# A change to a kernel

A Trainium2 kernel in raw Bass. Each change is traced through the code before it is run; then its result is given, and at the end why.

## The inputs

The reference program's inputs, by name, type and shape:

~~~text
L0_attn_x: float32 [2, 1024, 256]
L0_attn_Wq: float32 [256, 256]
L0_attn_Wk: float32 [256, 256]
L0_attn_Wv: float32 [256, 256]
L0_attn_Wo: float32 [256, 256]
L0_ffn_w_gate_up: float32 [2048, 256]
L0_ffn_w_down: float32 [256, 1024]
L1_attn_Wq: float32 [2048, 256]
L1_attn_Wk: float32 [512, 256]
L1_attn_Wv: float32 [512, 256]
L1_attn_Wo: float32 [256, 2048]
L1_attn_Wkc: float32 [32, 128]
L1_attn_Wgslc: float32 [16, 256]
L1_attn_Wgswa: float32 [16, 256]
L1_ffn_w_gate: float32 [1024, 256]
L1_ffn_w_up: float32 [1024, 256]
L1_ffn_w_down: float32 [256, 1024]
L2_attn_W_in: float32 [256, 4640]
L2_attn_b_in: float32 [4640]
L2_attn_conv_w: float32 [2560, 4]
L2_attn_conv_b: float32 [2560]
L2_attn_A_log: float32 [32]
L2_attn_D_param: float32 [32]
L2_attn_dt_bias: float32 [32]
L2_attn_norm_w: float32 [2048]
L2_attn_W_out: float32 [2048, 256]
L2_attn_b_out: float32 [256]
L2_attn_mup_vector: float32 [4640]
L2_ffn_w1: float32 [704, 256]
L2_ffn_w2: float32 [704, 256]
L2_ffn_w3: float32 [256, 704]
L3_attn_Ws: float32 [256, 32]
L3_attn_Wa: float32 [256, 32]
L3_attn_Wo: float32 [256, 256]
L3_attn_bo: float32 [256]
L3_ffn_router_w: float32 [256, 16]
L3_ffn_W1: float32 [16, 256, 512]
L3_ffn_W2: float32 [16, 512, 256]
~~~

## The kernel

This version passes the check below. Parts that the changes do not touch are left out, as marked.

~~~python
import numpy as np
from contextlib import ExitStack
import concourse.bass as bass
from concourse import mybir
F32 = mybir.dt.float32
U32 = mybir.dt.uint32
I32 = mybir.dt.int32
F32R = mybir.dt.float32r
ALU = mybir.AluOpType
ACT = mybir.ActivationFunctionType
AX = mybir.AxisListType
T = 2048
# ... lines 13 to 21 left out
        self.sem, self.base = sem, base
class Waits:
    def __init__(self, engine):
        self.engine, self.had = engine, {}
    def wait_ge(self, signal, n):
        n = n + signal.base if n > 0 else 0
        if n > self.had.get(signal.sem.name, 0):
            self.had[signal.sem.name] = n
            self.engine.wait_ge(signal.sem, n)
class Slots:
    def __init__(self, n):
        self.n, self.at, self.freed = n, -1, [None] * n
    def take(self, name, count):
        self.at = (self.at + 1) % self.n
        before, self.freed[self.at] = self.freed[self.at], (name, count)
        return self.at, before
class Order:
    def __init__(self):
        self.steps, self.count, self.no = [], {}, {}
    def add(self, *step):
        n = self.count.get(step[0], 0)
# ... lines 43 to 51 left out
class Net:
    def __init__(self, nc, ctx, ins, outs):
# ... lines 54 to 68 left out
        self.ident = self.sb(CONST0, 128)
        self.mask = self.sb(CONST0 + 128, 128)
        self.ones = self.sb(CONST0 + 256, 128)
        self.eps = self.sb(CONST0 + 384, 1)
        self.mhalf = self.sb(CONST0 + 388, 4)
# ... lines 74 to 126 left out
class Begin(Stage):
    def __init__(self, net):
        self.net = net
# ... lines 130 to 135 left out
    def pool(self, e, w):
        k = self.net
        e.memset(k.ones, 1.0)
        e.memset(k.eps, 1e-5)
        e.memset(k.mhalf, -0.5)
        e.memset(k.ident, 0.0).then_inc(self.blank.sem, 1)
        e.memset(k.mask, 0.0).then_inc(self.blank.sem, 1)
        w.wait_ge(self.blank, 2)
        e.affine_select(out=k.ident, in_=k.ident, compare_op=ALU.not_equal, fill=1.0, base=0, pattern=[[-1, 128]],
# ... lines 145 to 150 left out
        self.net, self.arrived, self.groups = net, arrived, groups
# ... lines 152 to 156 left out
    def __init__(self, net, name, pairs, more=0):
        self.net, self.pairs, self.after = net, pairs, []
# ... lines 159 to 165 left out
class Norm(Stage):
    def __init__(self, net, XN=None, work=WK0, x=None, inside=False, last=6):
        self.net, self.XN, self.x, self.inside, self.last = net, XN, x, inside, last
# ... lines 169 to 173 left out
        self.mean = net.flag("n_mean", 16)
# ... lines 175 to 185 left out
    def pe_turn(self, e, w, g):
# ... lines 187 to 190 left out
        for i in range(4 * g, 4 * g + 4):
            w.wait_ge(self.xn, i + 1)
            for c in range(2):
                t = e.transpose(self.banks(g)[:, c, (i % 4) * 128:(i % 4) * 128 + 128],
                                self.row(i)[:, c * 128:c * 128 + 128], self.net.ident)
            t.then_inc(self.turned.sem, 1)
    def act_root(self, e, w, g):
        w.wait_ge(self.mean, 4 * g + 4)
        e.activation(self.sd[:, 4 * g:4 * g + 4], self.mv[:, 4 * g:4 * g + 4, 1], ACT.Sqrt,
                     bias=self.net.eps).then_inc(self.root.sem, 1)
    def act_out(self, e, w, g):
        w.wait_ge(self.turned, 4 * g + 4)
        e.activation(self.net.XNT[:, :, g * 512:g * 512 + 512], self.banks(g), ACT.Copy).then_inc(self.out.sem, 1)
    def dve_stats(self, e, w, g):
# ... lines 205 to 209 left out
        for i in range(4 * g, 4 * g + 4):
            w.wait_ge(self.stat, i + 1)
            e.bn_aggr(self.mv[:, i, :], self.st[:, i, :]).then_inc(self.mean.sem, 1)
        if self.inside:
            w.wait_ge(self.mean, 4 * g + 4)
            e.tensor_scalar(self.sd[:, four], self.mv[:, four, 1], 1e-5, None, ALU.add).then_inc(self.add.sem, 1)
    def dve_rows(self, e, w, g):
# ... lines 217 to 221 left out
        w.wait_ge(self.mean, 4 * g + 4)
# ... lines 223 to 227 left out
    def pool_root(self, e, w, g):
        sd = self.sd[:, 4 * g:4 * g + 4]
        w.wait_ge(self.add, g + 1)
        e.tensor_tensor(sd, sd, self.net.mhalf, ALU.pow).then_inc(self.root.sem, 1)
class Ffn(Stage):
    def __init__(self, net, Wgu, Wd, load, norm, work=WK0, side=None, leave=True):
        self.net, self.Wgu, self.Wd, self.load, self.norm, self.side = net, Wgu, Wd, load, norm, side
# ... lines 235 to 254 left out
    def pe(self, e, w):
        PS, XNT = self.net.PS, self.net.XNT
        w.wait_ge(self.load.arrived, self.load.total)
        for step in self.order.steps:
# ... lines 259 to 287 left out
        for step in self.order.steps:
# ... lines 289 to 297 left out
        for step in self.order.steps:
# ... lines 299 to 324 left out
        self.net, self.h = net, heads
# ... lines 326 to 335 left out
        net, h = self.net, self.h
# ... lines 337 to 346 left out
class Heads0(Stage):
    def __init__(self, net):
        self.net = net
# ... lines 350 to 381 left out
    OWN = ("nturn", "warm", "scale", "nroot", "nout", "nstats", "nrows")
    def plan(self, net, ffn, norm, zeros):
# ... lines 384 to 386 left out
        self.pn, self.an, self.dn, self.gn = [{s: i + 1 for i, s in enumerate(s for s in o if s[0] not in self.OWN)}
                                              for o in self.orders]
        ring = Slots(3)
        self.slot = {}
        for step in p:
            if step[0] in ("v", "at"):
                self.slot[step] = ring.take("a", step)
            elif step[0] == "mt":
                self.slot[step] = ring.take("ad", step)
            elif step[0] in ("proj", "s1", "out", "ot"):
                self.slot[step] = ring.take("d", step)
        self.products = net.flag("a_products", len(self.pn))
        self.activations = net.flag("a_activations", len(self.an))
        self.results = net.flag("a_dve_results", len(self.dn))
        self.pooled = net.flag("a_pool_results", len(self.gn))
# ... lines 402 to 405 left out
    def order(self, engine):
# ... lines 407 to 410 left out
        def add(t, *step):
            steps.append((t + lag.get(step[0], 0.0), len(steps), step))
# ... lines 413 to 455 left out
        early = {"pe": [(-4, "nturn", 0), (-3, "nturn", 1), (-1.41, "nturn", 2), (-1.04, "nturn", 3)],
                 "act": [(-6, "warm"), (-5, "nroot", 0), (-4.9, "nroot", 1), (-4.8, "scale"), (-4, "nout", 0), (-3, "nout", 1),
# ... lines 458 to 460 left out
        for t, *step in early.get(engine, ()):
# ... lines 462 to 489 left out
    def take(self, w, key):
        i, before = self.slot[key]
        if before:
            if "a" in before[0]:
                w.wait_ge(self.activations, self.an[before[1]])
            if "d" in before[0]:
                w.wait_ge(self.results, self.dn[before[1]])
        return self.net.PS[:, 5 + i, :]
    def bank(self, key):
        return self.net.PS[:, 5 + self.slot[key][0], :]
# ... lines 500 to 511 left out
    def pe(self, e, w):
        net, PS, XNT, P = self.net, self.net.PS, self.net.XNT, self.products
        for step in self.orders[0]:
# ... lines 515 to 517 left out
            elif kind == "proj":
# ... lines 519 to 525 left out
                o = self.take(w, step)
# ... lines 527 to 529 left out
            elif kind == "v":
# ... lines 531 to 533 left out
                o = self.take(w, step)
# ... lines 535 to 538 left out
            elif kind == "s1":
# ... lines 540 to 545 left out
                o = self.take(w, step)
# ... lines 547 to 549 left out
            elif kind == "mt":
                u = step[1]
                o = self.take(w, step)
                w.wait_ge(self.results, self.dn["max", u])
                for i in range(4):
                    t = e.transpose(o[:, i * 128:i * 128 + 128],
                                    self.M[:, i].rearrange("p h c -> p (h c)").bitcast(F32), net.ident)
# ... lines 557 to 574 left out
            elif kind == "pv":
# ... lines 576 to 580 left out
                else:
                    w.wait_ge(self.pooled, self.gn["s2", u, j, 1])
# ... lines 583 to 590 left out
            elif kind == "ot":
                u = step[1]
                o = self.take(w, step)
                w.wait_ge(self.activations, self.an["o", u])
                for i in range(4):
                    t = e.transpose(o[:, i * 128:i * 128 + 128], self.Os[u % 2][:, i * 128:i * 128 + 128], net.ident)
                t.then_inc(P.sem, 1)
            elif kind == "at":
                _, b, i = step
                o = self.take(w, step)
                w.wait_ge(self.results, self.dn["ot", 8 * b + 7])
                for j in range(2):
                    for k in range(2):
                        c = (2 * j + k) * 128
                        t = e.transpose(o[:, c:c + 128], self.a[:, i + j, k * 128:k * 128 + 128], net.ident)
                t.then_inc(P.sem, 1)
            elif kind == "out":
                _, b, i = step
                o = self.take(w, step)
# ... lines 610 to 615 left out
    def act(self, e, w):
        PS, A = self.net.PS, self.activations
        for step in self.orders[1]:
            kind = step[0]
            if kind == "warm":
                e.activation(self.norm.sd[:, 15:16], self.net.eps, ACT.Sqrt)
# ... lines 622 to 625 left out
            elif kind == "scale":
                w.wait_ge(self.wq.arrived, self.wq.total)
                for i in range(2):
                    e.activation(self.W[0][i], self.W[0][i], ACT.Copy, scale=0.25).then_inc(self.scaled.sem, 1)
            elif kind == "proj":
                _, k, x, tt = step
                w.wait_ge(self.pooled, self.gn["turn", k, x, tt])
                self.wait_kept(w, k)
                e.activation(self.high[x][:, tt * 512:tt * 512 + 512], self.ra[x], ACT.Copy).then_inc(A.sem, 1)
            elif kind == "v":
# ... lines 636 to 640 left out
                e.activation(self.V[:, i, 0:272].rearrange("p (h c) -> p h c", h=16)[:, :, 0:16],
                             self.bank(step)[:, 0:256].rearrange("p (h d) -> p h d", h=16), ACT.Copy).then_inc(A.sem, 1)
            elif kind == "mt":
# ... lines 644 to 646 left out
                for h in range(2):
                    t = e.activation(self.QS[32 * h:32 * h + 2, u // 2 % 2, h, q * 512:q * 512 + 512],
                                     self.bank(step)[32 * h:32 * h + 2, :], ACT.Copy)
                t.then_inc(A.sem, 1)
            elif kind == "s2":
# ... lines 652 to 658 left out
                e.activation(self.PT[j % 2][:, 2 * a:2 * a + 2, c:512], PS[:, 2 * a:2 * a + 2, c:512],
                             ACT.Exp).then_inc(A.sem, 1)
            elif kind == "o":
# ... lines 662 to 665 left out
                e.activation(self.Os[u % 2], PS[:, 4, :], ACT.Copy).then_inc(A.sem, 1)
            elif kind == "at":
# ... lines 668 to 671 left out
                e.activation(self.aT.rearrange("p j k c -> p (j k c)"), self.bank(step), ACT.Copy).then_inc(A.sem, 1)
    def dve(self, e, w):
        D, X = self.results, self.net.X
        for step in self.orders[2]:
# ... lines 676 to 680 left out
            elif kind == "proj":
# ... lines 682 to 685 left out
                if i == 0:
                    if tt or k:
                        before = (k, x, 0) if tt else (k - 1, x, 1)
                        w.wait_ge(self.pooled, self.gn[("proj", *before)])
                        w.wait_ge(self.activations, self.an[("proj", *before)])
                    e.tensor_tensor(self.ra[x], self.bank(step), self.Tc[:, o], ALU.mult).then_inc(D.sem, 1)
                else:
                    if (k, x, tt) != (0, 0, 0):
                        before = (k, 0, tt) if x else (k, 1, 0) if tt else (k - 1, 1, 1)
                        w.wait_ge(self.pooled, self.gn[("turn", *before)])
                    e.tensor_tensor(self.rb, self.bank(step), self.Ts[:, o], ALU.mult).then_inc(D.sem, 1)
            elif kind == "s1":
# ... lines 698 to 702 left out
                o, nm = self.bank(step), self.nm[u % 2][:, r, t, h:h + 1]
# ... lines 704 to 726 left out
            elif kind == "mt":
# ... lines 728 to 730 left out
                for h in range(2, 4):
                    t = e.tensor_copy(self.QS[32 * h:32 * h + 2, u // 2 % 2, h, q * 512:q * 512 + 512],
                                      self.bank(step)[32 * h:32 * h + 2, :])
                t.then_inc(D.sem, 1)
            elif kind == "recip":
# ... lines 736 to 739 left out
                o = self.bank(("ot", u)).rearrange("p (t h c) -> p t h c", t=4, h=4)
                e.reciprocal(self.rc, o[:, :, :, 16]).then_inc(D.sem, 1)
            elif kind == "ot":
                u = step[1]
                b, G, z, q = self.units[u]
                o = self.bank(step).rearrange("p (t h c) -> p t h c", t=4, h=4)
# ... lines 746 to 752 left out
            elif kind == "out":
# ... lines 754 to 756 left out
                e.tensor_tensor(x, x, self.bank(step).rearrange("p (a b) -> p a b", a=2), ALU.add).then_inc(D.sem, 1)
    def pool(self, e, w):
        G = self.pooled
        for step in self.orders[3]:
# ... lines 761 to 766 left out
            elif kind == "proj":
                _, k, x, tt = step
                o = slice(tt * 512, tt * 512 + 512)
                w.wait_ge(G, self.gn["turn", k, x, tt])
# ... lines 771 to 780 left out
    def keep(self, e, w, k, x, tt):
# ... lines 782 to 784 left out
        w.wait_ge(self.pooled, self.gn["proj", k, x, tt])
# ... lines 786 to 834 left out
class Heads1(Stage):
    def __init__(self, net):
        self.net = net
# ... lines 838 to 848 left out
        self.G = sb(WK0 + 13312, 16, 16)
        self.sg = sb(WK0 + 13568, 512)
        work = WK0 + 13568
        self.P = [sb(work + 4096 * i, 4, 1024) for i in range(2)]
        self.PT = [sb(work + 8192 + 512 * i, 512) for i in range(3)]
        self.st = [sb(net.misc + 32 * i, 4, 8) for i in range(2)]
        self.scale = float(np.float32(1.0) / np.sqrt(np.float32(128.0)))
# ... lines 856 to 864 left out
    def plan(self, net, ffn, Wd, before):
        self.ffn, self.Wd, self.before = ffn, Wd, before
        self.units = [(G, qt) for G in range(8) for qt in range(8)]
        p, a, d, g = self.orders = [self.order(k) for k in ("pe", "act", "dve", "pool")]
        self.pn, self.an, self.dn, self.gn = [{s: i + 1 for i, s in enumerate(s for s in o if s[0] not in self.OWN)}
                                              for o in self.orders]
        ring = Slots(3)
        self.slot = {}
        for step in p:
            if step[0] in ("gate", "v", "turn"):
                self.slot[step] = ring.take("a", step)
            elif step[0] == "gturn":
                self.slot[step] = ring.take("d", ("gate",))
            elif step[0] == "proj":
                self.slot[step] = ring.take("d", ("rope",) + step[1:])
            elif step[0] == "out":
                self.slot[step] = ring.take("d", ("sum",) + step[1:])
# ... lines 882 to 885 left out
        self.products = net.flag("b_products", len(self.pn))
        self.activations = net.flag("b_activations", len(self.an))
        self.results = net.flag("b_dve_results", len(self.dn))
        self.pooled = net.flag("b_pool_results", len(self.gn))
        self.selected = net.flag("b_gate_first", 1)
    def order(self, engine):
        steps, lag = [], self.LAG[engine]
        pe, act, dve, pool = (engine == k for k in ("pe", "act", "dve", "pool"))
        def add(t, *step):
            steps.append((t + lag.get(step[0], 0.0), len(steps), step))
# ... lines 896 to 912 left out
        if not pool:
            add(-13.5 if pe else -13 if act else -11.5, "gate")
# ... lines 915 to 925 left out
        for n, (G, qt) in enumerate(self.units):
# ... lines 927 to 947 left out
        for G in range(8):
# ... lines 949 to 969 left out
    def bank(self, key):
        return self.net.PS[:, 4 + self.slot[key][0], :]
    def take(self, w, key):
        before = self.slot[key][1]
        if before:
            if before[0] == "a":
                w.wait_ge(self.activations, self.an[before[1]])
            else:
                w.wait_ge(self.results, self.dn[before[1]])
        return self.bank(key)
# ... lines 980 to 989 left out
    def pe(self, e, w):
        net, PS, XNT, P = self.net, self.net.PS, self.net.XNT, self.products
# ... lines 992 to 995 left out
        for step in self.orders[0]:
# ... lines 997 to 999 left out
            elif kind == "gate":
                o = self.take(w, step)
# ... lines 1002 to 1007 left out
            elif kind == "gturn":
                o = self.take(w, step)
                w.wait_ge(self.activations, self.an["gate",])
                for i in range(4):
                    t = e.transpose(o[:, i * 128:i * 128 + 128], self.sg[:, i * 128:i * 128 + 128], net.ident)
                t.then_inc(P.sem, 1)
            elif kind == "v":
                _, b, i = step
                o = self.take(w, step)
# ... lines 1017 to 1022 left out
            elif kind == "proj":
# ... lines 1024 to 1027 left out
                o = self.take(w, step)
# ... lines 1029 to 1032 left out
            elif kind == "score":
# ... lines 1034 to 1037 left out
                w.wait_ge(self.pooled, self.gn["rope", G, qt // 4, h])
# ... lines 1039 to 1043 left out
            elif kind == "turn":
                _, n, j = step
                p = self.take(w, step)
                w.wait_ge(self.pooled, self.gn["end", n, 2])
                w.wait_ge(self.results, self.dn["end", n, 3])
                for h in range(4):
                    t = e.transpose(p[:, h * 128:h * 128 + 128], self.P[n % 2][:, h, j * 128:j * 128 + 128], net.ident)
# ... lines 1051 to 1060 left out
            elif kind == "out":
                _, G, i = step
                p = self.take(w, step)
# ... lines 1064 to 1070 left out
    def act(self, e, w):
        PS, A = self.net.PS, self.activations
        for step in self.orders[1]:
# ... lines 1074 to 1076 left out
            elif kind == "gate":
                w.wait_ge(self.products, self.pn[step])
                e.activation(self.sg, self.bank(step), ACT.Sigmoid).then_inc(A.sem, 1)
            elif kind == "v":
# ... lines 1081 to 1084 left out
                e.activation(self.V[:, i, :], self.bank(step), ACT.Copy).then_inc(A.sem, 1)
            elif kind == "exp":
# ... lines 1087 to 1093 left out
                else:
                    w.wait_ge(self.results, self.dn["gate",])
                e.activation(self.P[n % 2][:, h, :nk], s[:, :nk], ACT.Exp, bias=st[:, 0, h:h + 1], scale=1.0,
                             accum_out=st[:, 1, h:h + 1]).then_inc(A.sem, 1)
            elif kind == "turn":
                w.wait_ge(self.products, self.pn[step])
                self.wait_turned(w, step)
                e.activation(self.turned(step), self.bank(step), ACT.Copy).then_inc(A.sem, 1)
            elif kind == "o":
# ... lines 1103 to 1107 left out
                e.activation(self.aT[:, :, qt * 128:qt * 128 + 128], PS[:, 7, :].rearrange("p (h q) -> p h q", h=4),
                             ACT.Copy).then_inc(A.sem, 1)
    def dve(self, e, w):
        X, D = self.net.X, self.results
        for step in self.orders[2]:
# ... lines 1113 to 1115 left out
            elif kind == "gate":
                w.wait_ge(self.products, self.pn["gturn",])
                o = self.bank(("gturn",)).rearrange("p (i j c) -> p j i c", i=4, j=4)
# ... lines 1119 to 1122 left out
            elif kind == "rope":
# ... lines 1124 to 1126 left out
                s, i = self.bank(("proj", G, tt, h)), self.part_no[step]
# ... lines 1128 to 1130 left out
                if i > 1:
                    w.wait_ge(self.pooled, self.gn[self.parts[i - 2]])
# ... lines 1133 to 1153 left out
            elif kind == "gated":
# ... lines 1155 to 1159 left out
                if n > 1:
                    if h < 3:
                        w.wait_ge(self.pooled, self.gn["end", n - 2, h])
# ... lines 1163 to 1172 left out
            elif kind == "sum":
# ... lines 1174 to 1176 left out
                e.tensor_tensor(x, x, self.bank(("out", G, i)).rearrange("p (a b) -> p a b", a=2), ALU.add).then_inc(D.sem, 1)
    def pool(self, e, w):
        S = self.pooled
        for step in self.orders[3]:
# ... lines 1181 to 1188 left out
            elif kind == "rope":
                _, G, tt, h = step
                dst = self.Kt[G % 2][:, tt * 512:tt * 512 + 512]
                w.wait_ge(S, self.gn["rotated", G, tt, h])
                e.tensor_scalar(dst, dst, self.scale, 1.0, ALU.mult, ALU.mult).then_inc(S.sem, 1)
# ... lines 1194 to 1204 left out
        self.net = net
# ... lines 1206 to 1221 left out
class Mamba(Stage):
    def __init__(self, net):
        self.net = net
# ... lines 1225 to 1242 left out
        self.sq = [sb(WA0 + 16960 + 512 * i, 512) for i in range(2)]
        self.rs = [sb(EX0 + 1024 + 8 * i, 8) for i in range(2)]
        self.mhalf = sb(EX0 + 1048, 8)
# ... lines 1246 to 1260 left out
class MambaSteps:
    def __init__(self, net, mem):
        self.net, self.m = net, mem
# ... lines 1264 to 1279 left out
    def pe_begin(self, e, w):
        net, m = self.net, self.m
# ... lines 1282 to 1289 left out
        for i in range(4):
            t = e.transpose(net.PS[:, 7, i * 128:i * 128 + 128], self.wide[:, i * 128:i * 128 + 128], net.ident)
        t.then_inc(self.back.sem, 1)
    def pe_piece(self, e, w, n):
        net, j = self.net, n - 14
        if 0 <= j < 4:
# ... lines 1296 to 1298 left out
            for i in range(4):
                t = e.transpose(net.PS[0:32, 6 + j % 2, i * 128:i * 128 + 128], self.W[1][:, j * 4 + i, :], net.ident)
            t.then_inc(self.turned.sem, 1)
    def act_begin(self, e, w):
        w.wait_ge(self.mm, 1)
        e.activation(self.wide, self.net.PS[:, 6, :], ACT.Copy).then_inc(self.held.sem, 1)
    def act_piece(self, e, w, n):
# ... lines 1306 to 1310 left out
        elif n == 13:
            w.wait_ge(self.a_in, 1)
            e.activation(W[1], W[1], ACT.Exp, scale=-1.0).then_inc(self.a.sem, 1)
        elif n in (20, 21):
            w.wait_ge(self.prod, 17)
            for j in (2 * n - 40, 2 * n - 39):
                o = slice(j * 512, j * 512 + 512)
                e.activation(m.R[0:64, o], self.rows[0:64, o], ACT.Copy).then_inc(self.high.sem, 1)
        if 10 <= n < 18:
            w.wait_ge(m.late.arrived, 16)
            for k in (2 * n - 20, 2 * n - 19):
                e.activation(m.Wout[:, k, :], m.Wout[:, k, :], ACT.Copy, scale=m.nw[:, k:k + 1])
    def dve_begin(self, e, w):
        net, m, W, c = self.net, self.m, self.W, self.lin
# ... lines 1325 to 1338 left out
    def dve_piece(self, e, w, n):
        net, m, W, R, c = self.net, self.m, self.W, self.rows, self.chain
# ... lines 1341 to 1368 left out
        elif 15 <= n < 19:
# ... lines 1370 to 1373 left out
            for i in range(4 * j, 4 * j + 4):
                o = slice(i * 128, i * 128 + 128)
                e.tensor_tensor_scan(R[32:64, o], R[0:32, o], net.ones[0:32, :], 1.0, ALU.mult,
# ... lines 1377 to 1380 left out
        elif n in (22, 23):
# ... lines 1382 to 1385 left out
                e.tensor_tensor(m.R[64:128, o], R[0:64, o], m.R[0:64, o], ALU.subtract)
    def pool_begin(self, e, w):
        m, ident = self.m, self.net.ident
        e.memset(m.mhalf, -0.5)
        e.tensor_tensor(m.pair, ident[:, 0:64], ident[:, 64:128], ALU.add)
        for i in range(4):
            e.tensor_copy(m.ident4[:, i * 128:i * 128 + 128], ident)
class MambaScan(Stage):
    N = 32
# ... lines 1395 to 1408 stand in the diff
            "pool": {"root": (17.5, 18.5, 32.7, 33.7)}}
    def __init__(self, net, mem, norm, clear):
        self.net, self.m, self.norm, self.clear = net, mem, norm, clear
        conv, half = self.conv, self.half = [], []
        for q in range(4):
            t = (8 * q, .0) if q == 0 else (8 * q, -1.0)
            conv += [(t, q // 2, 16 + q % 2, 0), (t, q // 2, 18 + q % 2, 1)]
        for u in range(16):
            conv += [((2 * u, 0.0), u // 8, 2 * (u % 8) + s, s) for s in range(2)]
        p, a, d, g = [self.order(k) for k in ("pe", "act", "dve", "pool")]
        self.orders = {"pe": p, "act": a, "dve": d, "pool": g}
        self.raws = [s[1:3] for s in p if s[0] == "raw" and s[3] == 0]
        self.raw = {r: i for i, r in enumerate(self.raws)}
        beside = [k for kinds in self.NORM.values() for k in kinds]
        self.pn, self.an, self.dn, self.gn = [{s: i + 1 for i, s in enumerate(s for s in o if s[0] not in beside)}
                                              for o in (p, a, d, g)]
        ring_a, ring_b = Slots(2), Slots(3)
        self.slot = {}
        for step in p:
            if step[0] in ("raw", "gate", "var", "out"):
                self.slot[step] = ring_a.take("a", ("mean", step[1]) if step[0] == "var" else step)
            elif step[0] in ("bt", "cb"):
                self.slot[step] = ring_b.take("a", step)
            elif step[0] in ("scan", "xd", "cp"):
                self.slot[step] = ring_b.take("d", step)
        self.products = net.flag("m_products", len(self.pn))
        self.activations = net.flag("m_activations", len(self.an))
        self.results = net.flag("m_dve_results", len(self.dn))
        self.pooled = net.flag("m_pool_results", len(self.gn))
        self.crep = [net.flag("m_crep%d" % i, 64 * 16) for i in range(2)]
        self.blank = net.flag("m_blank", 1)
    A, B, S, Y = (0, 1), (2, 3, 4), 7, (5, 6)
    def order(self, engine):
# ... lines 1442 to 1444 left out
        for (n, early), b, i, s in self.conv:
            t = n + early
            if "raw" in at:
                for tt in range(1 if engine == "pool" else 2):
                    add(t + at["raw"][s], "raw", b, i, *([] if engine == "pool" else [tt]))
# ... lines 1450 to 1457 left out
        for n in range(self.N):
            for kind, places in at.items():
                if kind in ("raw", "tap1", "tap2", "tap3", "silu") or (kind == "sel" and n % 2):
# ... lines 1461 to 1464 left out
        for kind, places in self.NORM[engine].items():
# ... lines 1466 to 1481 left out
    def wait_read(self, w):
        for s in range(2):
            w.wait_ge(self.products, self.pn["gate", self.N - 1, s])
# ... lines 1485 to 1487 left out
    def take(self, w, key, banks):
        i, before = self.slot[key]
        if before:
            engine, freed = before
            if engine == "a":
                w.wait_ge(self.activations, self.an[freed])
            else:
                w.wait_ge(self.results, self.dn[freed])
        return self.net.PS[:, banks[i], :]
    def bank(self, key, banks):
        return self.net.PS[:, banks[self.slot[key][0]], :]
    def pe(self, e, w):
        net, m, P = self.net, self.m, self.products
        ident, XNT = net.ident, net.XNT
        S = net.PS[:, self.S, 0:256].rearrange("p (c d) -> p c d", c=4)
        for step in self.orders["pe"]:
# ... lines 1504 to 1506 left out
            if kind == "raw":
                _, b, i, tt = step
                col = 2048 + i * 128
                p = self.take(w, step, self.A)
# ... lines 1511 to 1514 left out
            elif kind == "bt":
                _, q, r = step
                p = self.take(w, step, self.B)
                w.wait_ge(self.activations, self.an["silu", q // 2, 16 + q % 2])
                for c in range(4):
                    t = e.transpose(p[:, c * 128:c * 128 + 128],
                                    m.BC[:, q % 2, r * 512 + c * 128:r * 512 + c * 128 + 128], ident)
                t.then_inc(P.sem, 1)
            elif kind == "scan":
                hh = 4 * g + step[2]
                p = self.take(w, step, self.B)
                e.matmul(p, m.pair[:, hh:hh + 1].broadcast_to([128, 128]), m.R[:, tok], start=True,
                         stop=True).then_inc(P.sem, 1)
            elif kind == "xd":
                p = self.take(w, step, self.B)
                w.wait_ge(self.activations, self.an["silu", b, 2 * g])
                w.wait_ge(self.activations, self.an["silu", b, 2 * g + 1])
                for i in range(4):
                    c = c4 * 512 + (2 * step[2] + i // 2) * 128
                    t = e.transpose(p[:, i * 128:i * 128 + 128], m.XC[g % 2][:, i % 2, c:c + 128], ident)
                t.then_inc(P.sem, 1)
            elif kind == "cp":
                p = self.take(w, step, self.B)
                w.wait_ge(self.pooled, self.gn["sel", n // 2 * 2])
                e.matmul(p, m.sel[g % 2], m.R[:, tok], start=True, stop=True).then_inc(P.sem, 1)
            elif kind == "cb":
                q = slice(32 * (g % 4), 32 * (g % 4) + 32)
                p = self.take(w, step, self.B)
# ... lines 1543 to 1549 left out
            elif kind == "gate":
                col = (2 * g + step[2]) * 128
                p = self.take(w, step, self.A)
# ... lines 1553 to 1568 left out
            elif kind == "within":
                w.wait_ge(self.results, self.dn["cb", n])
                w.wait_ge(self.pooled, self.gn["cb", n])
# ... lines 1572 to 1592 left out
                    v = slice(i * 128, i * 128 + 128)
                    w.wait_ge(self.results, self.dn[("h", n, i - 1) if i else ("h", n - 1, 3)])
                    H = m.H[self.state(n, i - 1) % 4]
                    for h in range(4):
                        q = slice(32 * h, 32 * h + 32)
                        r = slice(64 * (h % 2), 64 * (h % 2) + 64)
                        t = e.matmul(net.PS[r, self.Y[h // 2], v], H[q, :], m.CP[q, o], start=False, stop=True,
                                     skip_group_check=True)
                t.then_inc(P.sem, 1)
            elif kind == "var":
# ... lines 1603 to 1611 stand in the diff
                w.wait_ge(self.pooled, self.gn["gate", n, 1])
                for j in range(2):
                    c = c4 * 512 + (2 * step[2] + j) * 128
                    for k in range(2):
                        t = e.matmul(p[:, j * 256:j * 256 + 256], m.Y[:, k, c:c + 128], m.Wout[:, 2 * g + k, :],
                                     start=(k == 0), stop=(k == 1))
                t.then_inc(P.sem, 1)
            elif kind == "turn":
                w.wait_ge(self.results, self.dn["end", self.N - 1, 1])
                w.wait_ge(self.results, self.dn["h", self.N - 1, 2])
                self.norm.pe_turn(e, w, n)
    def act(self, e, w):
        net, m, A = self.net, self.m, self.activations
        for step in self.orders["act"]:
            kind, n = step[:2]
            if kind == "raw":
                _, b, i, tt = step
                tile = 16 + i
                r = self.raw[b, i]
# ... lines 1631 to 1633 left out
                e.activation(m.RAW[:, r % 2, 3 + tt * 512:3 + tt * 512 + 512], self.bank(step, self.A),
                             ACT.Identity, scale=m.mup[:, tile:tile + 1],
                             bias=m.bm[:, tile:tile + 1]).then_inc(A.sem, 1)
            elif kind == "silu":
# ... lines 1638 to 1640 left out
                e.activation(dst, dst, ACT.Silu, bias=m.cb[:, i:i + 1]).then_inc(A.sem, 1)
            elif kind == "bt":
# ... lines 1643 to 1646 left out
                e.activation(m.BT[:, 4 * r:4 * r + 4, q % 2 * 128:q % 2 * 128 + 128],
                             self.bank(step, self.B).rearrange("p (a b) -> p a b", a=4), ACT.Copy).then_inc(A.sem, 1)
            elif kind == "cb":
                w.wait_ge(self.products, self.pn[step])
                if n > 0:
                    w.wait_ge(self.results, self.dn["cb", n - 1])
                    w.wait_ge(self.pooled, self.gn["cb", n - 1])
                e.activation(m.CB, self.bank(step, self.B), ACT.Copy).then_inc(A.sem, 1)
            elif kind == "gate":
                s = step[2]
                tile = 2 * self.where(n)[1] + s
                w.wait_ge(self.products, self.pn[step])
                if n > 0:
                    w.wait_ge(self.pooled, self.gn["gate", n - 1, s])
                e.activation(m.Z[s], self.bank(step, self.A), ACT.Silu, scale=m.mup[:, tile:tile + 1],
                             bias=m.bm[:, tile:tile + 1]).then_inc(A.sem, 1)
            elif kind == "square":
                s = step[2]
# ... lines 1665 to 1680 stand in the diff
                w.wait_ge(self.products, self.pn[step])
                w.wait_ge(self.pooled, self.gn["mean", n])
                if n > 0:
# ... lines 1684 to 1690 stand in the diff
                self.norm.act_out(e, w, n)
    def dve(self, e, w):
        net, m, D = self.net, self.m, self.results
        S = net.PS[:, self.S, 0:256].rearrange("p (c d) -> p c d", c=4)
        for step in self.orders["dve"]:
            kind, n = step[:2]
            b, g, c4 = self.where(n)
            half = slice(c4 * 512, c4 * 512 + 512)
            four = slice(c4 * 4, c4 * 4 + 4)
            if kind == "tap":
                _, b, i, k = step
                dst = self.taps(b, i)
                if k == 1:
                    w.wait_ge(self.pooled, self.gn["raw", b, i])
                else:
                    w.wait_ge(D, self.dn["tap", b, i, k - 1])
                e.scalar_tensor_tensor(dst, m.RAW[:, self.raw[b, i] % 2, k:k + 1024], m.cw[:, i * 4 + k:i * 4 + k + 1],
                                       dst, ALU.mult, ALU.add).then_inc(D.sem, 1)
            elif kind == "scan":
# ... lines 1710 to 1713 left out
                e.tensor_tensor_scan(m.LT[:, h, four, :].rearrange("p a b -> p (a b)"), self.bank(step, self.B),
                                     m.ident4, 0.0, ALU.mult, ALU.add).then_inc(D.sem, 1)
            elif kind == "xd":
# ... lines 1717 to 1720 left out
                e.tensor_tensor(m.XD[:, c:c + 2, :].rearrange("p c (h d) -> p c h d", h=4),
                                self.bank(step, self.B).rearrange("p (c h d) -> p c h d", c=2, h=4),
                                m.dt[:, b * 8 + c:b * 8 + c + 2, 4 * g:4 * g + 4].unsqueeze(3).broadcast_to(
                                    [128, 2, 4, 64]), ALU.mult).then_inc(D.sem, 1)
            elif kind == "cp":
                p = self.bank(step, self.B)
# ... lines 1727 to 1772 left out
            elif kind == "stats":
                half = (14, 15, 30, 31)[n]
                w.wait_ge(self.clear.done, 48)
                w.wait_ge(self.pooled, self.gn["out", half, 0])
                w.wait_ge(self.pooled, self.gn["out", half, 1])
# ... lines 1778 to 1781 left out
    def pool(self, e, w):
        net, m, G = self.net, self.m, self.pooled
        e.memset(m.RAW[:, :, 0:3], 0.0).then_inc(self.blank.sem, 1)
        for step in self.orders["pool"]:
            kind, n = step[:2]
            if kind == "raw":
                _, b, i = step
                w.wait_ge(self.blank, 1)
                w.wait_ge(self.activations, self.an["raw", b, i, 0])
                w.wait_ge(self.activations, self.an["raw", b, i, 1])
# ... lines 1792 to 1800 left out
                e.tensor_scalar(self.taps(b, i), m.RAW[:, self.raw[b, i] % 2, 0:1024], m.cw[:, i * 4:i * 4 + 1], 1.0,
# ... lines 1802 to 1815 left out
            elif kind == "gate":
                s = step[2]
                y = m.Y[:, s, n % 2 * 512:n % 2 * 512 + 512]
                w.wait_ge(self.results, self.dn["end", n, s])
                w.wait_ge(self.activations, self.an["gate", n, s])
                e.tensor_tensor(y, y, m.Z[s], ALU.mult).then_inc(G.sem, 1)
            elif kind == "square":
                w.wait_ge(self.activations, self.an["square", n, 0])
                w.wait_ge(self.activations, self.an["square", n, 1])
                e.tensor_tensor(m.sq[0], m.sq[0], m.sq[1], ALU.add).then_inc(G.sem, 1)
# ... lines 1826 to 1832 stand in the diff
                w.wait_ge(self.activations, self.an[step])
                if n > 1:
                    w.wait_ge(G, self.gn["out", n - 2, step[2]])
                x = net.X[:, i:i + 2, :].rearrange("p a b -> p (a b)")
                e.tensor_tensor(x, x, m.O[step[2]], ALU.add).then_inc(G.sem, 1)
            elif kind == "root":
                self.norm.pool_root(e, w, n)
    def sp(self, e, w):
        m = self.m
        for n in range(self.N):
# ... lines 1843 to 1851 left out
class Quantize:
    def __init__(self, net):
        self.net = net
# ... lines 1855 to 1869 left out
    def pe_piece(self, e, w, n):
        if n == 6:
            w.wait_ge(self.sum, 3)
            e.matmul(self.net.PS[:, 6, 0:3], self.net.ones, self.st[:, 0:3], start=True, stop=True).then_inc(self.all.sem, 1)
# ... lines 1874 to 1886 left out
        elif n in (8, 16, 24):
# ... lines 1888 to 1895 left out
class Ternary(Stage):
    def __init__(self, net, mem, q, steps, before):
        self.net, self.m, self.q, self.steps, self.before = net, mem, q, steps, before
# ... lines 1899 to 1930 left out
        for step in self.order.steps:
# ... lines 1932 to 1967 left out
    def high(self, e, w, n):
# ... lines 1969 to 1971 left out
        e.activation(self.H[n % 9][:r, 0, :], self.prod[n % 3][:r, :], ACT.Copy).then_inc(self.hi.sem, 1)
    def act(self, e, w):
        XNT = self.net.XNT
        for step in self.order.steps:
            n = self.order.no[step]
            if step[0] == "split":
# ... lines 1978 to 1982 left out
                e.activation(self.XP[n % 2][:, 0], XNT[:, :, n * 512:n * 512 + 512], ACT.Copy).then_inc(self.first.sem, 1)
# ... lines 1984 to 1999 left out
        for step in self.order.steps:
# ... lines 2001 to 2022 left out
        net = self.net
        for step in self.order.steps:
# ... lines 2025 to 2059 left out
        self.G = [sb(MW + 258 * i, 258) for i in range(3)] + [sb(P0 + 1024 + 258 * i, 258) for i in range(5)]
# ... lines 2061 to 2066 left out
    def __init__(self, net, first, last, signal=None):
        self.net, self.first, self.last = net, first, last
        self.arrived = signal or net.flag("w_experts", 32 * 16)
        self.after = []
# ... lines 2071 to 2079 left out
        self.net, self.m = net, mem
# ... lines 2081 to 2086 left out
class Router(Stage):
    def __init__(self, net, mem, clear):
        self.net, self.m, self.clear = net, mem, clear
# ... lines 2090 to 2094 left out
        self.both, self.S, self.before = (sb(MW + 1280 + 256 * i, 16, 16) for i in range(3))
# ... lines 2096 to 2128 left out
    def pe(self, e, w):
        net, m = self.net, self.m
# ... lines 2131 to 2137 left out
        for b in range(2):
# ... lines 2139 to 2144 left out
            if b == 0:
                w.wait_ge(self.held, 1)
                for i in range(4):
                    t = e.transpose(PS[:, 7, i * 128:i * 128 + 128], self.wide[:, i * 128:i * 128 + 128], net.ident)
                t.then_inc(self.mm.sem, 1)
    def pe_count(self, e, w):
        net, PS = self.net, self.net.PS
# ... lines 2152 to 2156 left out
        e.matmul(PS[:, 7, 0:256], net.ones, flat(self.before), start=False, stop=True)
        e.matmul(PS[:, 7, 256:272], net.ones, self.S[:, :, 15], start=True, stop=True,
                 skip_group_check=True).then_inc(self.cum.sem, 1)
    def act(self, e, w):
        m, PS = self.m, self.net.PS
        w.wait_ge(self.narrow, 1)
        e.activation(self.wide, PS[:, 6, :], ACT.Copy).then_inc(self.held.sem, 1)
        for b in range(2):
            r = slice(32 * b, 32 * b + 32)
            w.wait_ge(self.qk, b + 1)
            for j in range(2):
                kb = slice(j * 512, j * 512 + 512)
                e.activation(m.QT[r, kb], PS[64 * j:64 * j + 32, b, :], ACT.Copy)
                t = e.activation(m.KT[r, kb], PS[64 * j + 32:64 * j + 64, b, :], ACT.Copy,
                                 scale=float(np.float32(1.0 / np.sqrt(32))))
# ... lines 2172 to 2204 left out
    def dve_place(self, e, w):
# ... lines 2206 to 2221 left out
        e.tensor_tensor_scan(self.inc, self.net.ones[:, 0:16], self.ne, 0.0, ALU.mult, ALU.add).then_inc(k.sem, 1)
# ... lines 2223 to 2256 left out
        for dst, step, n in ((self.io, 1, 16), (self.io128, 128, 16), (self.io47, 1, SLOTS)):
# ... lines 2258 to 2280 left out
class Attend3(Stage):
    def __init__(self, net, mem, router, bias, experts, units):
        self.net, self.m, self.router, self.bias, self.units = net, mem, router, bias, units
# ... lines 2284 to 2317 left out
        self.pn, self.an, self.dn = p.at, a.at, d.at
        for step in order.steps:
# ... lines 2320 to 2342 left out
        self.products = net.flag("c_products", p.n)
        self.activations = net.flag("c_activations", a.n)
        self.results = net.flag("c_dve_results", d.n)
        self.P = [net.sb(mem.AW + 1024 * i, 1024) for i in range(2)]
# ... lines 2347 to 2359 left out
    def pe(self, e, w):
        net, m, PS, P = self.net, self.m, self.net.PS, self.products
        for step in self.order.steps:
# ... lines 2363 to 2383 left out
            elif kind == "turn":
# ... lines 2385 to 2391 left out
                for n, j in enumerate(self.blocks(i, r)):
                    t = e.transpose(PS[:, 4 + r, n * 128:n * 128 + 128], self.P[i % 2][:, j * 128:j * 128 + 128],
                                    net.ident)
# ... lines 2395 to 2409 left out
            elif kind == "back":
                nb = self.nb[i % 2]
                w.wait_ge(self.results, self.dn["norm", i])
                for c in range(2):
                    t = e.transpose(PS[:, 6 + i % 2, 256 + c * 128:384 + c * 128], nb[:, c * 128:c * 128 + 128], net.ident)
# ... lines 2415 to 2422 left out
    def act(self, e, w):
        PS, A = self.net.PS, self.activations
        self.router.act_gap(e, w)
        for step in self.order.steps:
            kind, i = step[0], step[min(1, len(step) - 1)]
            if kind == "exp":
# ... lines 2429 to 2433 left out
                e.activation(self.P[i % 2][:, :nk], s[:, :nk], ACT.Exp, bias=st[:, 0, 0:1], scale=1.0,
                             accum_out=st[:, 1, 0:1]).then_inc(A.sem, 1)
            elif kind == "turn" and step[2] == 0:
# ... lines 2437 to 2440 left out
                e.activation(self.PT[0][:, 0:n], PS[:, 4, 0:n], ACT.Copy).then_inc(A.sem, 1)
            elif kind == "back":
# ... lines 2443 to 2445 left out
                e.activation(self.nb[i % 2][:, 256:512], PS[:, 6 + i % 2, 256:512], ACT.Copy).then_inc(A.sem, 1)
    def dve(self, e, w):
        net, m, PS, X, D = self.net, self.m, self.net.PS, self.net.X, self.results
        for step in self.order.steps:
# ... lines 2450 to 2483 left out
            elif kind == "sum":
                b, qt = self.units[i]
                x = X[:, b * 8 + qt, :]
                w.wait_ge(self.bias.added, 16)
                w.wait_ge(self.products, self.pn["out", i])
                e.tensor_tensor(x, x, PS[:, 6 + i % 2, 0:256], ALU.add).then_inc(D.sem, 1)
class Experts(Stage):
    def __init__(self, net, mem, router, weights):
        self.net, self.m, self.router, self.weights = net, mem, router, weights
        at = mem.MW
        self.G = mem.G
# ... lines 2495 to 2507 left out
    def pe_turn(self, e, w, s):
# ... lines 2509 to 2511 left out
        for k in range(2):
            t = e.transpose(self.net.PS[:, s % 2, k * 128:k * 128 + 128], self.g(s)[:, k * 128:k * 128 + 128],
                            self.net.ident)
# ... lines 2515 to 2551 left out
    def act(self, e, w):
        PS = self.net.PS
        for n in range(-1, SLOTS + 1):
# ... lines 2555 to 2560 left out
            if s >= 0:
                w.wait_ge(self.dn, s + 1)
                w.wait_ge(self.out[s % 3], 16 * (s // 3))
                e.activation(self.Yb[s % 3], PS[:, 6 + s % 2, 0:256], ACT.Copy,
                             scale=self.g(s)[:, 257:258]).then_inc(self.yc.sem, 1)
# ... lines 2566 to 2600 left out
class Combine(Stage):
    def __init__(self, net, mem, experts):
        self.net, self.m, self.x = net, mem, experts
# ... lines 2604 to 2607 left out
    def dve(self, e, w):
        X, Y = self.net.X, self.m.YT
# ... lines 2610 to 2630 left out
def stages(net):
# ... lines 2632 to 2637 left out
    h.plan(net, f, Norm(net, work=h.work, x=x), zeros)
# ... lines 2639 to 2643 left out
    h.late.after = [(ffn.d, 8)]
    clear = Clear(net)
    f = Load(net, "w_ffn", [(Wgu, "l1_wgu")], 1)
    f.after = [(ffn.u, 32)]
# ... lines 2648 to 2653 left out
    m.late.after = [(q.high, 3), (ffn.u, 32)]
# ... lines 2655 to 2659 left out
    m.load.after = [(scan.products, len(scan.pn))]
    weights.after = [(scan.activations, len(scan.an)), (scan.results, len(scan.dn)), (scan.pooled, len(scan.gn))]
    out += [scan, m.load, weights, Barrier(net)]
    bias = Bias3(net, m)
    out += [bias]
    router = Router(net, m, clear)
    late = LoadExperts(net, 14, 16, weights.arrived)
    late.after = [(router.qk, 2)]
    x = Experts(net, m, router, weights)
    units = [(b, 2 * i + q) for i in range(4) for b in range(2) for q in range(2)]
    x.attend = Attend3(net, m, router, bias, x, units)
# ... lines 2671 to 2674 left out
        net = Net(nc, ctx, ins, outs)
# ... lines 2676 to 2768 left out
~~~

## The check

Each version is built for the chip and then run in the instruction-level simulator with its race detector on. The run must end, and the outputs must be finite and agree with the reference within bounds. A version can fail by a data race, a semaphore race, a deadlock, NaN or inf, wrong values, a read of memory that it has not written, or a refusal by the build. The simulator fills memory that was never written with NaN and refuses most reads of bytes that still belong to an earlier tile.

## Change 1, to the kernel above

~~~diff
--- before.py
+++ after.py
@@ -1395,14 +1395,14 @@
     AT = {
         "pe": {"raw": (-2.5, -2), "scan": (-1.1, -1, -0.8, -0.6), "xd": (-0.75, -0.6), "cp": (-0.2,),
              "cb": (-0.74,), "st": (0.05,), "within": (0.25,), "across": (0.6,), "gate": (0.15, 0.3), "var": (1.45,),
-             "out": (1.85, 2.2)},
+             "flip": (1.6,), "out": (1.85, 2.2)},
         "act": {"raw": (-2.45, -2), "silu": (-1.4, -1.2), "cb": (-0.5,), "gate": (0.15, 0.35),
-             "square": (1.05, 1.1), "mean": (1.45,), "out": (1.95, 2.2)},
+             "square": (1.05, 1.1), "spread": (1.48,), "mean": (1.62,), "out": (1.95, 2.2)},
         "dve": {"tap1": (-1.8, -1.7), "tap2": (-1.8, -1.5), "tap3": (-1.8, -1.4),
              "scan": (-1, -0.8, -0.65, -0.5), "xd": (-0.65, -0.4), "cp": (-0.25,), "bd": (-0.4,), "cb": (-0.4,),
              "h": (0.2, 0.3, 0.3, 0.5), "end": (0.65, 0.7)},
         "pool": {"raw": (-2.45, -2.2), "sel": (-1.1,), "cb": (-0.5,), "gate": (0.55, 0.6), "square": (1.15,),
-             "mean": (1.42,), "out": (1.85, 2.35)},
+             "mean": (1.62,), "out": (1.85, 2.35)},
     }
     NORM = {"pe": {"turn": (32.5, 32.6, 33.3, 34.2)}, "act": {"xnt": (32.6, 32.7, 33.4, 34.3)},
             "dve": {"stats": (17.0, 18.0, 32.6, 33.6), "rows": (32.0, 32.1, 33.2, 34.0)},
@@ -1603,9 +1603,12 @@
                 p = self.take(w, step, self.A)
                 w.wait_ge(self.pooled, self.gn["square", n])
                 for i in range(4):
-                    t = e.matmul(p[:, 2 * i:2 * i + 2], m.sq[0][:, i * 128:i * 128 + 128], net.ones[:, 0:2], start=True,
-                                 stop=True)
-                t.then_inc(P.sem, 1)
+                    t = e.matmul(p[32 * i:32 * i + 32, 0:128], net.ones[:, 0:32], m.sq[0][:, i * 128:i * 128 + 128],
+                                 start=True, stop=True)
+                t.then_inc(P.sem, 1)
+            elif kind == "flip":
+                w.wait_ge(self.activations, self.an["spread", n])
+                e.transpose(self.bank(("var", n), self.A)[:, 128:256], m.sq[1][:, 0:128], ident).then_inc(P.sem, 1)
             elif kind == "out":
                 p = self.take(w, step, self.A)
                 w.wait_ge(self.pooled, self.gn["gate", n, 0])
@@ -1665,16 +1668,21 @@
                 c4 = n % 2
                 w.wait_ge(self.pooled, self.gn["gate", n, s])
                 if n > 0:
-                    w.wait_ge(self.products, self.pn["var", n - 1])
+                    w.wait_ge(self.products, self.pn["flip", n - 1])
                     w.wait_ge(self.pooled, self.gn["square", n - 1])
                 e.activation(m.sq[s], m.Y[:, s, c4 * 512:c4 * 512 + 512], ACT.Square).then_inc(A.sem, 1)
+            elif kind == "spread":
+                w.wait_ge(self.products, self.pn["var", n])
+                w.wait_ge(self.pooled, self.gn["square", n])
+                e.activation(m.sq[1][:, 0:128], self.bank(("var", n), self.A)[:, 0:128], ACT.Identity,
+                             scale=1.0 / 256.0, bias=net.eps).then_inc(A.sem, 1)
             elif kind == "mean":
-                w.wait_ge(self.products, self.pn["var", n])
+                w.wait_ge(self.products, self.pn["flip", n])
                 if n > 1:
                     w.wait_ge(A, self.an["out", n - 2, 0])
                     w.wait_ge(A, self.an["out", n - 2, 1])
-                e.activation(m.rs[n % 2], self.bank(("var", n), self.A)[:, 0:8], ACT.Identity, scale=1.0 / 256.0,
-                             bias=net.eps).then_inc(A.sem, 1)
+                e.activation(m.rs[n % 2][:, 0:4], self.bank(("var", n), self.A)[:, 128:256:32],
+                             ACT.Copy).then_inc(A.sem, 1)
             elif kind == "out":
                 r = step[2]
                 p = self.bank(step, self.A)
@@ -1684,7 +1692,7 @@
                     w.wait_ge(self.pooled, self.gn["out", n - 1, r])
                 for j in range(2):
                     t = e.activation(m.O[r][:, j * 256:j * 256 + 256], p[:, j * 256:j * 256 + 256], ACT.Copy,
-                                     scale=m.rs[n % 2][:, 2 * (2 * r + j):2 * (2 * r + j) + 1])
+                                     scale=m.rs[n % 2][:, 2 * r + j:2 * r + j + 1])
                 t.then_inc(A.sem, 1)
             elif kind == "xnt":
                 self.wait_read(w)
@@ -1826,7 +1834,7 @@
             elif kind == "mean":
                 r = m.rs[n % 2]
                 w.wait_ge(self.activations, self.an[step])
-                e.tensor_tensor(r, r, m.mhalf, ALU.pow).then_inc(G.sem, 1)
+                e.tensor_tensor(r[:, 0:4], r[:, 0:4], m.mhalf[:, 0:4], ALU.pow).then_inc(G.sem, 1)
             elif kind == "out":
                 b, g, c4 = self.where(n)
                 i = b * 8 + c4 * 4 + 2 * step[2]
~~~

### Trace

1. The hunks in order:
   - `AT`: PE gains `"flip": (1.6,)`; ACT gains `"spread": (1.48,)`; ACT `mean` moves from 1.45 to 1.62, Pool `mean` from 1.42 to 1.62.
   - PE `var`: four matmuls write `p[32i:32i+32, 0:128]`, stationary `ones[:, 0:32]`, moving `sq[0]` in blocks of 128. A new `flip` transposes `m.sq[1][:, 0:128]` into columns 128:256 of the bank of `("var", n)`.
   - ACT: `square` waits on `flip` n-1; new `spread` writes `sq[1][:, 0:128]`; `mean` reads `128:256:32` into `rs[n % 2][:, 0:4]`.
   - ACT `out`: the scale column becomes `2 * r + j`.
   - Pool `mean`: the power covers 4 columns instead of 8.

2. Arithmetic of `var`. With a stationary operand [128, 32] of ones and a moving operand [128, 128], row 32i+r of the output, column t, is the channel sum for token i*128+t. The outputs start at partitions 0, 32, 64 and 96, which are legal column tiles, and one row is 128 fp32, 512 bytes of a 2 KiB bank. Each `start=True` clears bits in its own quadrant of the bank only, as the Trainium skill's PSUM page describes, and nothing accumulates here anyway. The values are right.

3. Arithmetic of `spread`, `flip`, `mean`. `spread` gives sum/256 + eps on 128 partitions, with `net.eps` as a [128, 1] bias. The transpose puts row 32i+r at column 128+32i+r, so `128:256:32` picks columns 128, 160, 192, 224: blocks 0, 1, 2, 3, each with its token on the partition. The old form kept block i at column 2i, the new at column i, and `2 * r + j` matches for r, j in 0..1: 0, 1, 2, 3. Columns 4:8 of `rs` are no longer written, but neither the new power nor the new scale reads them.

4. Does `spread` overwrite `sq[1]` while Pool still reads it? Pool `square` reads `sq[0]` and `sq[1]`; `spread` has `w.wait_ge(self.pooled, self.gn["square", n])`. That closes it. The next writer is `square` n+1 on ACT, which waits on `self.pn["flip", n]`. The flip follows `var` n on PE, and matmuls complete in program order, so that one wait also covers the reads of `sq[0]`.

5. Do PE and ACT touch the bank at once? `spread` waits on product `var` n, `flip` waits on activation `spread` n, `mean` waits on product `flip` n. Write, read, write, read are chained. The slot is released by `("mean", step[1])`, so no later owner gets the bank before `mean` has read it. Memory is safe; the question that remains is whether the chain can run in the queue orders.

6. Which ring_a steps stand between `var` n and `flip` n on PE? The ring takes `raw`, `gate`, `var`, `out` in PE order, with `Slots(2)`. At loop trip n=0 `var` stands at 1.45 and `flip` at 1.6. The gates of n=1 stand at 1.15 and 1.3, before `var`; the outs of n=0 at 1.85 and 2.2, after `flip`. For raws, `conv += [((2 * u, 0.0), u // 8, 2 * (u % 8) + s, s) ...]` and `add(t + at["raw"][s], "raw", b, i, ...[tt])` with PE offsets -2.5 and -2. For u=2, s=0 the time is 4 - 2.5 = 1.5, with two steps, tt=0 and tt=1. So the PE order around there is `var` 0 (1.45), `raw` (0, 4) tt 0 (1.5), `raw` (0, 4) tt 1 (1.5), `flip` 0 (1.6). The line that sorts is left out; the raws are all added before the loop over n, while the table gives interleaved times, and the orders serve a passing two-slot ring, so order by time is what these numbers mean.

7. Slots for that stretch. Call the slot of `var` 0 s. `raw` tt 0 takes 1-s. `raw` tt 1 takes s again, and its `before` is `("a", ("mean", 0))`. `take` then does `w.wait_ge(self.activations, self.an[freed])`, that is, PE waits for `mean` 0 on ACT before it issues `raw` tt 1, hence before it reaches `flip` 0.

8. Can `mean` 0 finish without `flip` 0? Its first line is `w.wait_ge(self.products, self.pn["flip", n])`. `flip` 0 has a later count in `self.products` than `raw` tt 1, since both are in `self.pn` in PE order. So PE waits on ACT's `mean` 0, which waits on PE's `flip` 0, which sits behind PE's wait. That is a cycle on the printed lines.

9. ACT shows a second closing of the same loop: `raw` on ACT stands at 4 - 2.45 = 1.55, ahead of `mean` at 1.62. It reads the bank of tt 1, so ACT needs product `raw` tt 1 before it can even reach `mean` 0. In the passing form `var` at 1.45 was the only product `mean` needed and `mean` at 1.45 came before 1.55, so the slot was released in time.

10. Does it depend on n? An even trip: n=2 has `var` at 3.45 and `flip` at 3.6, and u=3 gives raws at 3.5, the same pattern. An odd trip: n=1 has `var` 2.45 and `flip` 2.6; no 2u - 2.5 falls at 2.5, and the q list gives 8q - 1 - 2.5, so 4.5 for q=1, which hits n=3. At n=30 u would have to be 17, beyond `range(16)`, so the last trips are free. The first hit is n=0.

11. Remaining places. Pool `mean` waits on `self.an[step]`, as before, and `out` on ACT waits on Pool `mean`; neither can loosen the cycle. The new operands are legal: an fp32 transpose into PSUM, ACT reading PSUM with a step of 32 elements, `ALU.pow` on four SBUF columns.

12. Weighed: values and orderings of memory are sound, so no race, NaN or wrong value comes first. The fault is an order one. At n=0 two `raw` products stand between `var` and `flip` on a two-slot ring, and the second needs the slot that only `mean` 0, and so `flip` 0, can free. It does not depend on timing, only on the fixed instruction orders. The forecast is that PE and ACT stop and wait on each other for ever.

Verdict before the run: it deadlocks (chance of passing: 3 in 100).

### Result

The version deadlocked.

~~~text
DeadlockException: Deadlock detected!
simulate(): machine quiescent with 56 timeline(s) still parked — deadlock:
  core 0 I-15425: parked on SemWait { wait: SyncWait { sync_type: semaphore, id: 195, ant_name: Some("m_products"), wait_mode: sem_ge_imm, wait_value: Some(49), wait_reg: None }, receive_overhead_ns: 8 }
  core 0 I-21326: parked on SemWait { wait: SyncWait { sync_type: semaphore, id: 195, ant_name: Some("m_products"), wait_mode: sem_ge_imm, wait_value: Some(51), wait_reg: None }, receive_overhead_ns: 7 }
[cut]
~~~

## Trying a fix

Steps 6 to 9 found the cycle. The parked `m_products` waits, 49 and 51, likely stand for `raw` tt 1 and a product behind it; no engine is named and the list is cut. `flip` and `mean` must precede those `raw` steps, so the `AT` times are mended.

~~~diff
--- before.py
+++ after.py
@@ -1396,12 +1396,12 @@
         "pe": {"raw": (-2.5, -2), "scan": (-1.1, -1, -0.8, -0.6), "xd": (-0.75, -0.6), "cp": (-0.2,),
              "cb": (-0.74,), "st": (0.05,), "within": (0.25,), "across": (0.6,), "gate": (0.15, 0.3), "var": (1.45,),
-             "flip": (1.6,), "out": (1.85, 2.2)},
+             "flip": (1.48,), "out": (1.85, 2.2)},
         "act": {"raw": (-2.45, -2), "silu": (-1.4, -1.2), "cb": (-0.5,), "gate": (0.15, 0.35),
-             "square": (1.05, 1.1), "spread": (1.48,), "mean": (1.62,), "out": (1.95, 2.2)},
+             "square": (1.05, 1.1), "spread": (1.48,), "mean": (1.49,), "out": (1.95, 2.2)},
         "dve": {"tap1": (-1.8, -1.7), "tap2": (-1.8, -1.5), "tap3": (-1.8, -1.4),
              "scan": (-1, -0.8, -0.65, -0.5), "xd": (-0.65, -0.4), "cp": (-0.25,), "bd": (-0.4,), "cb": (-0.4,),
              "h": (0.2, 0.3, 0.3, 0.5), "end": (0.65, 0.7)},
         "pool": {"raw": (-2.45, -2.2), "sel": (-1.1,), "cb": (-0.5,), "gate": (0.55, 0.6), "square": (1.15,),
-             "mean": (1.62,), "out": (1.85, 2.35)},
+             "mean": (1.49,), "out": (1.85, 2.35)},
     }
     NORM = {"pe": {"turn": (32.5, 32.6, 33.3, 34.2)}, "act": {"xnt": (32.6, 32.7, 33.4, 34.3)},
~~~

`flip` at 1.48 precedes PE's `raw` at 1.5, and ACT's `mean` at 1.49 precedes its `raw` at 1.55, so `raw` tt 1 finds its slot freed. Pool `mean` at 1.49 again precedes Pool's `cb` and `raw`. No wait or buffer changes. The risk is a left-out step between the new times, or a wrong value in the new arithmetic that the deadlock hid; both look small. Chance of passing: 88 in 100.

The patched version passed the check.

The pass confirms that the deadlock is gone and the new arithmetic agrees with the reference in the simulator; the patched version was not run on a chip. The patch cures the cycle by order, giving up PE's chance to issue `raw` between `var` and `flip`. "must precede" is needed only for `raw` tt 1, since tt 0 takes the other slot, and it holds while `("mean", step[1])` frees the slot. Naming the parked steps guessed at left-out lines. Pool's move was not tested alone.

## Why change 1 failed

The rule is that of in-order queues over a ring: a step that waits in `take` holds back its own product and every product behind it, so the release it waits for must not need one of these, whether by its own wait or by a step ahead of it in its own queue. It comes from `take` and the two slots of `ring_a`. Before the change `mean`, at 1.45 on ACT, needed no PE product after `var`.

A chip would hang too (not run): the Trainium skill's hang page names unsatisfiable semaphore waits as a cause.

The trace in hindsight. The verdict before the run was right, and steps 6 to 8 decided it. Step 6 rested on a left-out line for the sort, as it said; the deadlock and the pass of the patched version both fit that order. Step 9's block is likely where ACT really parks, though the message does not name the steps. The deadlock did not test the values in steps 2 and 3; the pass of the patched version supports them in the simulator.

To carry over. When a step that releases a ring slot is made to wait on a later product of the queue that takes from the ring, list what that queue issues before that product and check whether any of it takes the same slot. Check too that no step ahead of the releasing step on its own queue needs a product that is held back in this way.
